# A change to a kernel

A Trainium2 kernel in Tile for eight cores. Each change is traced through the code before it is run; then its result is given, and at the end why.

## The reference

~~~python
import numpy as np
import jax
import jax.numpy as jnp
def _softmax(x, axis=-1):
    return jax.nn.softmax(x, axis=axis)
def _gelu(x):
    return jax.nn.gelu(x, approximate=True)
def _silu(x):
    return jax.nn.silu(x)
def _sigmoid(x):
    return jax.nn.sigmoid(x)
def _layernorm(x, axis=-1, eps=1e-5):
    m = jnp.mean(x, axis=axis, keepdims=True)
    v = jnp.var(x, axis=axis, keepdims=True)
    return (x - m) / jnp.sqrt(v + eps)
def _scatter_add(tgt, idx, src, axis=0):
    return tgt.at[idx].add(src)
def _segment_sum(src, seg, n):
    return jax.ops.segment_sum(src, seg, n)
kernel_name = 'mk_adj_preln_d1_adj_256_d006ec'
def setup_float32(seed: int = 0):
    np.random.seed(seed)
    _w = jnp.asarray
    def _rec_inputs():
        import jax
        import jax.numpy as jnp
        _gk = jax.random.key(0)
        x = -0.000929 + 1 * jax.random.normal(jax.random.fold_in(_gk, 1), (8192, 256), jnp.float32)
        _a = jax.random.bernoulli(jax.random.fold_in(_gk, 2), 0.00390625, (8192, 8192))
        _a = jnp.logical_or(_a, jnp.swapaxes(_a, -1, -2))
        _a = jnp.logical_or(_a, jnp.eye(8192, dtype=bool))
        _af = _a.astype(jnp.float32)
        _af = _af * jax.random.uniform(jax.random.fold_in(_gk, 3), (8192, 8192), jnp.float32, 0.05, 1)
        adj = _af
        return x, adj
    x, adj = _rec_inputs()
    def _L0_gnn_setup():
        import jax, jax.numpy as jnp
        import numpy as np
        N = 4096
        IN = 256
        H = 8
        D = 32
        ALPHA = 0.2
        key = jax.random.key(0)
        ks = jax.random.split(key, 9)
        xav = lambda k, sh: jax.random.normal(k, sh, jnp.float32) * np.float32(np.sqrt(2.0 / (sh[0] + sh[-1])))
        return {'x': jax.random.normal(ks[0], (N, IN), jnp.float32), 'adj_matrix': jax.random.uniform(ks[1], (N, N), jnp.float32), 'W': xav(ks[2], (H * D, IN)), 'We': xav(ks[3], (H, 1)), 'be': jnp.zeros((H,), jnp.float32), 'a_src': xav(ks[4], (H, D)), 'a_dst': xav(ks[5], (H, D)), 'Wr': xav(ks[6], (H * D, IN)), 'br': jnp.zeros((H * D,), jnp.float32)}
    _L0_gnn_all = _L0_gnn_setup()
    _L0_gnn_in = {k: v for k, v in _L0_gnn_all.items() if k in ('W', 'We', 'be', 'a_src', 'a_dst', 'Wr', 'br', )}
    del _L0_gnn_all
    return {
        "x": x,
        "adj": adj,
        "L0_gnn_W": _L0_gnn_in["W"],
        "L0_gnn_We": _L0_gnn_in["We"],
        "L0_gnn_be": _L0_gnn_in["be"],
        "L0_gnn_a_src": _L0_gnn_in["a_src"],
        "L0_gnn_a_dst": _L0_gnn_in["a_dst"],
        "L0_gnn_Wr": _L0_gnn_in["Wr"],
        "L0_gnn_br": _L0_gnn_in["br"],
    }
def reference_float32(x, adj, L0_gnn_W, L0_gnn_We, L0_gnn_be, L0_gnn_a_src, L0_gnn_a_dst, L0_gnn_Wr, L0_gnn_br):
    import jax
    import jax.numpy as jnp
    def _L0_gnn_ref(x, adj_matrix, W, We, be, a_src, a_dst, Wr, br):
        import jax, jax.numpy as jnp
        import numpy as np
        N = 4096
        IN = 256
        H = 8
        D = 32
        ALPHA = 0.2
        n = x.shape[0]
        h = (x @ W.T).reshape(n, H, D)
        s_src = jnp.einsum('nhd,hd->nh', h, a_src)
        s_dst = jnp.einsum('nhd,hd->nh', h, a_dst)
        attn = s_src[:, None, :] + s_dst[None, :, :]
        attn = attn + adj_matrix[:, :, None] * We[:, 0] + be
        mask = (adj_matrix > 0)[:, :, None]
        attn = jnp.where(mask, attn, -jnp.inf)
        attn = jax.nn.leaky_relu(attn, ALPHA)
        attn = jax.nn.softmax(attn, axis=1)
        h_out = jnp.einsum('ijh,jhd->ihd', attn, h).reshape(n, H * D)
        return h_out + x @ Wr.T + br
    h = jnp.maximum(_layernorm(x, axis=-1), 0.0)
    x = x + _L0_gnn_ref(h, adj, L0_gnn_W, L0_gnn_We, L0_gnn_be, L0_gnn_a_src, L0_gnn_a_dst, L0_gnn_Wr, L0_gnn_br)
    return x
_drawn_inputs = setup_float32
def setup_float32(seed=0):
    import zlib
    import numpy as np
    out = dict(_drawn_inputs(seed))
    spreads = {'L0_gnn_be': (0.0, 0.8), 'L0_gnn_br': (0.0, 0.1)}
    factors = {'L0_gnn_We': 4.996, 'L0_gnn_a_src': 3.188}
    for name, (base, spread) in spreads.items():
        noise = np.random.default_rng([zlib.crc32(name.encode()), seed]).standard_normal(out[name].shape)
        drawn = base * np.exp(spread * noise) if base else spread * noise
        out[name] = jnp.asarray(drawn.astype(out[name].dtype))
    for name, factor in factors.items():
        out[name] = (out[name] * factor).astype(out[name].dtype)
    return out
def setup_inputs():
    return {k: jnp.asarray(v).astype(jnp.bfloat16) for k, v in setup_float32(0).items()}
def reference(**inputs):
    out = reference_float32(**{k: v.astype(jnp.float32) for k, v in inputs.items()})
    return jax.tree.map(lambda v: v.astype(jnp.bfloat16), out)
~~~

## The kernel

This version passes the check below.

~~~python
import numpy as np
import ml_dtypes
import concourse.bass as bass
from concourse import mybir
from concourse.kernels.custom_comms.mesh import tile_mesh_allgather_device
BF = mybir.dt.bfloat16
F32 = mybir.dt.float32
U16 = mybir.dt.uint16
U32 = mybir.dt.uint32
I32 = mybir.dt.int32
A = mybir.AluOpType
AF = mybir.ActivationFunctionType
AX = mybir.AxisListType
H, D, C, NI, P = 8, 32, 256, 8, 128
RW = 272
TOFF = 264
KC = 2048
GROUP = [list(range(8))]
def input_shard_spec():
    s = ("core_a", "core_b", "hbm")
    return {"x": (s, None), "adj": (s, None)}
def kernel(tc, ins, outs):
    nc = tc.nc
    x, adj = ins["x"], ins["adj"]
    W, We, be = ins["L0_gnn_W"], ins["L0_gnn_We"], ins["L0_gnn_be"]
    a_src, a_dst = ins["L0_gnn_a_src"], ins["L0_gnn_a_dst"]
    Wr, br = ins["L0_gnn_Wr"], ins["L0_gnn_br"]
    out = outs[0]
    bf = ml_dtypes.bfloat16
    def rows(ap, s, r):
        return ap[s * 512:(s + 1) * 512, :].rearrange("(p r) c -> r p c", r=4)[r]
    with tc.sbuf_pool(name="const", bufs=1) as cp:
        ident = cp.tile([P, P], BF, name="ident")
        nc.sync.dma_start(ident[:], nc.inline_tensor(np.eye(P).astype(bf), name="c_ident")[:, :])
        blk = np.zeros((P, 2, H), np.float32)
        for t in range(2):
            for p in range(P):
                blk[p, t, (t * P + p) // D] = 1
        blkc = cp.tile([P, 2, H], BF, name="blkc")
        nc.scalar.dma_start(blkc[:], nc.inline_tensor(blk.astype(bf), name="c_blk")[:, :, :])
        ones1 = cp.tile([1, P], BF, name="ones1")
        nc.vector.memset(ones1[:], 1.0)
        wew = cp.tile([P, H], BF, name="wew")
        nc.sync.dma_start(wew[:], We[:, :].rearrange("h o -> o h").to_broadcast([P, H]))
        beb = cp.tile([P, H], BF, name="beb")
        nc.sync.dma_start(beb[:], be[:].unsqueeze(0).to_broadcast([P, H]))
        brr = cp.tile([1, C], BF, name="brr")
        nc.sync.dma_start(brr[:], br[:].unsqueeze(0))
        sres = cp.tile([P, NI, H], F32, name="sres")
        resid = cp.tile([P, NI, C], BF, name="resid")
        mine = cp.tile([P, NI, RW], BF, name="mine")
        HT = cp.tile([P, 16, 4, RW], BF, name="HT")
        key = [cp.tile([P, KC], F32, name=f"key{c}") for c in range(8192 // KC)]
        for c, k in enumerate(key):
            nc.gpsimd.iota(k[:].bitcast(I32), [[1, KC]], base=c * KC, channel_multiplier=0)
        zero = cp.tile([P, H, 33], BF, name="zero")
        nc.vector.memset(zero[:], 0.0)
        wkey = cp.tile([P, P], F32, name="wkey")
        nc.gpsimd.iota(wkey[:].bitcast(I32), [[1, P]], base=0, channel_multiplier=0)
        def const(name, arr, dt):
            t = cp.tile(list(arr.shape), dt, name=name)
            nc.gpsimd.dma_start(t[:], nc.inline_tensor(arr, name="c_" + name)[tuple([slice(None)] * arr.ndim)])
            return t
        pi = np.arange(P)
        jrev = const("jrev", np.eye(P)[::-1].astype(bf), BF)
        selw = np.zeros((P, 8, P), np.float32)
        for e in range(8):
            for l in range(4):
                cc, g = np.arange(l * 32, l * 32 + 32), np.arange(32)
                selw[e * 4 + l, e, cc] = 1
                selw[32 + l * 8 + e, e, cc] = -(31 - 2 * g)
                selw[64 + l * 8 + e, e, cc] = -1
                selw[96, e, cc] = -(g * g // 16 * 16)
                selw[97, e, cc] = -(g * g % 16)
        selw = const("selw", selw.astype(bf), BF)
        gcol = const("gcol", (pi % 32)[:, None].astype(np.float32), F32)
        OHs = cp.tile([P, 4, 4, 8, P], BF, name="OHs")
        rq = [cp.tile([P, 4, H, P], BF, name=f"rq{k}") for k in range(2)]
        segw = const("segw", np.repeat(np.arange(1, 65, dtype=np.float32)[None], P, 0), F32)
        rowb = const("rowb", np.stack([((it // 4) * 512 + pi * 4 + it % 4) * 64.0 - 1 for it in range(NI)], 1).astype(np.float32), F32)
        shl = cp.tile([P, NI, H], BF, name="shl")
        wd = cp.tile([P, H, P], BF, name="wd")
        for h in range(H):
            nc.vector.tensor_tensor(wd[:, h, :], ident[:], wew[:, h:h + 1].to_broadcast([P, P]), A.mult)
        adjw = adj[:, :].rearrange("r (s w) -> (r s) w", w=P)
        with tc.tile_pool(name="dr", bufs=1, space=bass.MemoryType.DRAM) as dr, \
                tc.sbuf_pool(name="wa", bufs=2) as wa:
            NC = 8192 // KC
            T = [{} for _ in range(NI)]
            def hi(ap, n):
                return ap.bitcast(BF).rearrange("p (e t) -> p e t", t=2)[:, :, 1]
            def lo(ap):
                return ap.bitcast(U16).rearrange("p (e t) -> p e t", t=2)[:, :, 0]
            def a_load(it):
                T[it]["at"] = []
                for c in range(NC):
                    at = wa.tile([P, KC], BF, name="at", bufs=4)
                    nc.sync.dma_start(at[:], rows(adj, it // 4, it % 4)[:, c * KC:(c + 1) * KC])
                    T[it]["at"].append(at)
            def a_key(it, c):
                nc.gpsimd.tensor_copy(hi(key[c][:], KC), T[it]["at"][c][:])
            def a_max(it, s):
                if s == 0:
                    T[it]["cand"] = wa.tile([P, 64, 8], F32, name="cand", bufs=1)
                c, o = divmod(s * P, KC)
                nc.vector.max(T[it]["cand"][:, s, :], key[c][:, o:o + P])
            def a_win(it):
                t = T[it]
                cand = t["cand"]
                fl = wa.tile([P, 64], F32, name="fl")
                nc.vector.scalar_tensor_tensor(
                    fl[:], cand[:].bitcast(BF).rearrange("p s (e t) -> p s e t", t=2)[:, :, 7, 1], 0.0, segw[:], A.is_gt, A.mult)
                f8 = wa.tile([P, 8], F32, name="f8")
                nc.vector.max(f8[:], fl[:])
                sg = wa.tile([P, 1], F32, name="sg")
                nc.vector.tensor_scalar(sg[:], f8[:, 0:1], 1.0, None, A.max)
                wix = wa.tile([P, 1], U32, name="wix")
                nc.vector.tensor_tensor(wix[:], sg[:], rowb[:, it:it + 1], A.add)
                so = wa.tile([P, 1], F32, name="so")
                nc.vector.tensor_scalar(so[:], sg[:], 1.0, 128.0, A.subtract, A.mult)
                win = wa.tile([P, P], BF, name="win")
                nc.gpsimd.indirect_dma_start(win[:], None, adjw, bass.IndirectOffsetOnAxis(ap=wix[:], axis=0))
                t["so"], t["win"] = so, win
                t["mk"] = wa.tile([P, P], F32, name="mk")
                t["cand2"] = wa.tile([P, 520], F32, name="cand2", bufs=1)
            def a_merge(it, s):
                t = T[it]
                cs = t["cand"][:, s * 4:(s + 1) * 4, :].rearrange("p a e -> p (a e)")
                m8 = t["mk"][:, s * 8:(s + 1) * 8]
                nc.vector.max(m8, cs)
                nc.vector.match_replace(t["cand2"][:, s * 32:(s + 1) * 32], m8, cs, 0.0)
            def a_left(it):
                t = T[it]
                nc.vector.tensor_copy(hi(wkey[:], P), t["win"][:])
                w8 = wa.tile([P, 8], F32, name="w8")
                nc.vector.max(w8[:], wkey[:])
                wk2 = wa.tile([P, P], F32, name="wk2")
                nc.vector.match_replace(wk2[:], w8[:], wkey[:], 0.0)
                c2 = t["cand2"][:, 512:520]
                nc.vector.max(c2, wk2[:])
                nc.vector.tensor_scalar(lo(c2), lo(c2), t["so"][:, 0:1], None, A.add)
                t["lk"] = wa.tile([P, 8], F32, name="lk")
                nc.vector.max(t["lk"][:], t["cand2"][:])
            with tc.sbuf_pool(name="pro", bufs=1) as pr, \
                    tc.tile_pool(name="prps", bufs=2, space=bass.MemoryType.PSUM) as pp:
                xs = pr.tile([P, NI, C], BF, name="xs")
                for it in range(NI):
                    (nc.sync, nc.scalar)[it % 2].dma_start(
                        xs[:, it, :], rows(x, it // 4, it % 4))
                wsb = pr.tile([P, 2, C], BF, name="wsb")
                nc.sync.dma_start(wsb[:], W[:, :].rearrange("(t p) c -> p t c", p=P))
                wrsb = pr.tile([P, 2, C], BF, name="wrsb")
                nc.scalar.dma_start(wrsb[:], Wr[:, :].rearrange("(t p) c -> p t c", p=P))
                acol = pr.tile([P, 2, 2], BF, name="acol")
                nc.sync.dma_start(acol[:, :, 0:1], a_dst[:, :].rearrange("(t h) d -> (h d) t", t=2).unsqueeze(2))
                nc.scalar.dma_start(acol[:, :, 1:2], a_src[:, :].rearrange("(t h) d -> (h d) t", t=2).unsqueeze(2))
                a_load(0)
                for c in range(NC):
                    if c < 2:
                        nc.scalar.activation(hi(key[c][:], KC), T[0]["at"][c][:], AF.Copy)
                    else:
                        a_key(0, c)
                rw = pr.tile([P, 2, C + 32], BF, name="rw")
                wrT = pr.tile([P, 2, C], BF, name="wrT")
                for src, dst in ((wsb, rw), (wrsb, wrT)):
                    pt = pp.tile([P, 2, C], BF, name="pt", tag="pt")
                    for ch in range(2):
                        for t in range(2):
                            nc.tensor.transpose(pt[:, ch, t * P:(t + 1) * P], src[:, t, ch * P:(ch + 1) * P], ident[:])
                    nc.vector.tensor_copy(dst[:, :, 0:C], pt[:])
                Am = pr.tile([P, 2, 2, H], BF, name="Am")
                for t in range(2):
                    for k in range(2):
                        nc.vector.tensor_tensor(Am[:, t, k, :], blkc[:, t, :],
                                                acol[:, t, k:k + 1].to_broadcast([P, H]), A.mult)
                for ch in range(2):
                    pa = pp.tile([P, 16], F32, name="pa")
                    for t in range(2):
                        nc.tensor.matmul(pa[:], wsb[:, t, ch * P:(ch + 1) * P], Am[:, t], start=t == 0, stop=t == 1)
                    nc.vector.tensor_copy(rw[:, ch, C:C + 16], pa[:])
                    nc.vector.tensor_tensor(rw[:, ch, C + 16:C + 32], pa[:], rw[:, ch, C:C + 16], A.subtract)
                st = pr.tile([P, NI, 6], F32, name="st")
                mv = pr.tile([P, NI, 2], F32, name="mv")
                rs = pr.tile([P, NI], F32, name="rs")
                nb = pr.tile([P, NI], F32, name="nb")
                for g in range(2):
                    for it in range(g * 4, g * 4 + 4):
                        nc.vector.bn_stats(st[:, it, :], xs[:, it, :])
                        nc.vector.bn_aggr(mv[:, it, :], st[:, it, :])
                    gs = slice(g * 4, g * 4 + 4)
                    nc.vector.tensor_scalar(rs[:, gs], mv[:, gs, 1], 1e-5, None, A.add)
                    nc.scalar.activation(rs[:, gs], rs[:, gs], AF.Sqrt)
                    nc.vector.reciprocal(rs[:, gs], rs[:, gs])
                    nc.vector.scalar_tensor_tensor(nb[:, gs], mv[:, gs, 0], -1.0, rs[:, gs], A.mult, A.mult)
                h0T = pr.tile([P, 2, NI, P], BF, name="h0T")
                nc.vector.memset(mine[:, :, 0:264].rearrange("p i (h e) -> p i h e", h=H)[:, :, :, D:D + 1], 1.0)
                for it in range(NI):
                    h0 = pr.tile([P, C], BF, name="h0", bufs=3)
                    nc.scalar.activation(h0[:], xs[:, it, :], AF.Relu, bias=nb[:, it:it + 1], scale=rs[:, it:it + 1])
                    pt = pp.tile([P, 2, P], BF, name="ph", tag="pt")
                    for ch in range(2):
                        nc.tensor.transpose(pt[:, ch, :], h0[:, ch * P:(ch + 1) * P], ident[:])
                    nc.vector.tensor_copy(h0T[:, :, it, :], pt[:])
                    ph = pp.tile([P, C + 32], F32, name="phh")
                    for ch in range(2):
                        nc.tensor.matmul(ph[:], h0T[:, ch, it, :], rw[:, ch, :], start=ch == 0, stop=ch == 1)
                    nc.scalar.activation(mine[:, it, 0:264].rearrange("p (h e) -> p h e", h=H)[:, :, 0:D],
                                         ph[:, 0:C].rearrange("p (h d) -> p h d", h=H), AF.Copy)
                    sv = pr.tile([P, 16], F32, name="sv", bufs=2)
                    nc.vector.tensor_copy(sv[:], ph[:, C + 16:C + 32])
                    nc.vector.tensor_tensor(sv[:], sv[:], ph[:, C:C + 16], A.add)
                    nc.vector.tensor_copy(mine[:, it, TOFF:TOFF + H], sv[:, 0:8])
                    nc.vector.tensor_tensor(sres[:, it, :], sv[:, 8:16], beb[:], A.add)
                    if it % 4 == 3:
                        g = it // 4
                        tile_mesh_allgather_device(
                            tc, HT[:].rearrange("p (R s) r c -> s p R (r c)", R=8)[g],
                            mine[:, g * 4:g * 4 + 4, :].rearrange("p i c -> p (i c)"), "R p f -> S p R f", replica_groups=GROUP)
                        if g == 0:
                            nc.gpsimd.memset(rq[0][96:P].rearrange("p q h n -> p (q h n)").bitcast(I32), 0x3F803F80)
                for it in range(NI):
                    pq = pp.tile([P, C], F32, name="pq", tag="pa")
                    for ch in range(2):
                        nc.tensor.matmul(pq[:], h0T[:, ch, it, :], wrT[:, ch, :], start=ch == 0, stop=False)
                    nc.tensor.matmul(pq[:], ident[:], xs[:, it, :], start=False, stop=False)
                    nc.tensor.matmul(pq[:], ones1[:], brr[:], start=False, stop=True)
                    nc.scalar.activation(resid[:, it, :], pq[:], AF.Copy)
            nc.gpsimd.memset(OHs[:].rearrange("p l q e n -> p (l q e n)").bitcast(F32), 0.0)
            nc.gpsimd.memset(rq[1][96:P].rearrange("p q h n -> p (q h n)").bitcast(I32), 0x3F803F80)
            nc.vector.tensor_copy(shl[:], sres[:])
            tab = dr.tile([8192, RW], BF, name="tab")
            for s in (0, 2, 4, 6, 8, 10, 12, 14, 1, 3, 5, 7, 9, 11, 13, 15):
                nc.scalar.dma_start(tab[s * 512:(s + 1) * 512, :].rearrange("(p r) c -> p r c", r=4), HT[:, s])
            psx = tc.tile_pool(name="ps", bufs=1, space=bass.MemoryType.PSUM)
            ps = psx.__enter__()
            wkx = tc.sbuf_pool(name="wk", bufs=2, reuse_waits="tile")
            wk = wkx.__enter__()
            def b_bits(it):
                t = T[it]
                mlo = lo(t["mk"][:])
                t1 = wk.tile([P, P], U16, name="t1")
                t2 = wk.tile([P, P], U16, name="t2")
                t3 = wk.tile([P, P], U16, name="t3")
                tg = wk.tile([P, 2, 4, 4, 8], BF, name="tg")
                nc.vector.tensor_scalar(t1[:], mlo, 5, 12, A.logical_shift_right, A.bitwise_and)
                nc.vector.tensor_scalar(t2[:], mlo, 3, None, A.bitwise_and)
                nc.vector.tensor_scalar(t3[:], mlo, 2, 31, A.logical_shift_right, A.bitwise_and)
                nc.vector.tensor_tensor(t1[:], t1[:], t2[:], A.add)
                nc.vector.tensor_copy(tg[:, 0].rearrange("p q l e -> p q e l"), t1[:].rearrange("p (q e l) -> p q e l", q=4, l=4))
                nc.vector.tensor_copy(tg[:, 1].rearrange("p q l e -> p q e l"), t3[:].rearrange("p (q e l) -> p q e l", q=4, l=4))
                t["tg"] = tg
                t["mb"] = wk.tile([P, P], BF, name="mb")
                nc.vector.tensor_scalar(t["mb"][:], hi(t["mk"][:], P), 0.0, -1e30, A.is_le, A.mult)
            def b_lix(it):
                t = T[it]
                t["lix"] = wk.tile([P, 8], U32, name="lix")
                nc.vector.tensor_copy(t["lix"][:], lo(t["lk"][:]))
                t["lmb"] = wk.tile([P, 8], F32, name="lmb")
                nc.vector.tensor_scalar(t["lmb"][:], hi(t["lk"][:], 8), 0.0, -1e30, A.is_le, A.mult)
            def b_tr(it):
                pg = ps.tile([P, 2, P], F32, name="pg", tag="pw", bufs=4)
                for k, m_ in ((0, jrev), (1, ident)):
                    nc.tensor.matmul(pg[:, k, :], T[it]["tg"][:, k].rearrange("p q l e -> p (q l e)"), m_[:],
                                     start=True, stop=True, skip_group_check=True)
                T[it]["pg"] = pg
            def b_pack(it):
                t = T[it]
                pg = t["pg"]
                pk = wk.tile([P, 32], F32, name="pk")
                pku = wk.tile([P, 32], U16, name="pku")
                pv = pg[:, 0, :].rearrange("p (e n) -> p e n", n=4)
                gT = wk.tile([P, 2, P], BF, name="gT")
                nc.vector.tensor_copy(gT[:, 0, :], pg[:, 1, :])
                nc.vector.scalar_tensor_tensor(gT[:, 1, :], gT[:, 0, :], -31.0, gT[:, 0, :], A.add, A.mult)
                nc.vector.tensor_scalar(pk[:], pv[:, :, 3], 16.0, None, A.mult)
                nc.vector.tensor_tensor(pk[:], pk[:], pv[:, :, 2], A.add)
                nc.vector.scalar_tensor_tensor(pk[:], pk[:], 16.0, pv[:, :, 1], A.mult, A.add)
                nc.vector.scalar_tensor_tensor(pku[:], pk[:], 16.0, pv[:, :, 0], A.mult, A.add)
                tgd = dr.tile([P, 32], U16, name="tgd", bufs=2)
                gd = dr.tile([2, P, P], BF, name="gd", bufs=2)
                nc.sync.dma_start(gd[:, :, :].rearrange("k p n -> p k n"), gT[:])
                nc.sync.dma_start(tgd[:, :], pku[:])
                t["tgd"], t["gd"] = tgd, gd
            def b_bcast(it):
                t = T[it]
                tagB = wk.tile([P, 4, 8, 32], U16, name="tagB", bufs=3)
                gB = wk.tile([P, 4, 8, P], BF, name="gB", bufs=1)
                for l in range(4):
                    nc.sync.dma_start(gB[l * 32:(l + 1) * 32], t["gd"][0].rearrange("(q l e) n -> l q (e n)", l=4, e=8)[l].unsqueeze(0).to_broadcast([32, 4, 8 * P]))
                for l in range(4):
                    nc.sync.dma_start(tagB[l * 32:(l + 1) * 32], t["tgd"][:, :].rearrange("(q l e) n -> l q (e n)", l=4, e=8)[l].unsqueeze(0).to_broadcast([32, 4, 256]))
                t["tagB"], t["gB"] = tagB, gB
            def b_rq(it):
                t = T[it]
                rqt = rq[it % 2]
                for k in range(2):
                    for q in range(4):
                        nc.sync.dma_start(rqt[32 + 32 * k:64 + 32 * k, q], t["gd"][k, q * 32:(q + 1) * 32, :].unsqueeze(1).to_broadcast([32, H, P]))
            def b_px(it):
                t = T[it]
                t["y"] = wk.tile([P, 136, H], F32, name="y", bufs=1)
                t["px"] = [ps.tile([P, 64, H], F32, name=f"px{b}") for b in range(2)]
            def b_px2(it, b, k):
                t = T[it]
                mhi = hi(t["mk"][:], P)
                px = t["px"][b]
                if k == 0:
                    nc.tensor.matmul(px[:], ident[:], t["mb"][:, b * 64:(b + 1) * 64].unsqueeze(2).to_broadcast([P, 64, H]),
                                     start=True, stop=False)
                elif k <= 1:
                    nc.tensor.matmul(px[:], ident[:], shl[:, it, :].unsqueeze(1).to_broadcast([P, 64, H]),
                                     start=False, stop=False)
                else:
                    for h in range((k - 2) * 4, (k - 1) * 4):
                        nc.tensor.matmul(px[:, :, h], wd[:, h, :], mhi[:, b * 64:(b + 1) * 64], start=False, stop=False)
            def b_oh(it):
                t = T[it]
                gf = t["gB"][:].rearrange("p q e n -> p (q e n)")
                nc.vector.tensor_scalar(gf, gf, gcol[:, 0:1], None, A.is_equal)
                for l in range(4):
                    nc.sync.dma_start(OHs[l * 32:(l + 1) * 32, l], t["gB"][l * 32:(l + 1) * 32])
            def b_t(it, q, k):
                t = T[it]
                for e in range(k, k + 1):
                    sr = q * 8 + e
                    for l in range(4):
                        sl = sr * 4 + l
                        nc.tensor.matmul_sparse(t["px"][sl // 64][:, sl % 64, :], OHs[:, l, q, e, :], t["tagB"][:, q, e, :],
                                                HT[:, sr // 2, :, TOFF:TOFF + H], start=False, stop=sl % 64 == 63)
            def b_left(it):
                t = T[it]
                G = wk.tile([P, 8, RW], BF, name="G", bufs=1)
                for k in range(8):
                    nc.gpsimd.indirect_dma_start(G[:, k, :], None, tab[:, :], bass.IndirectOffsetOnAxis(ap=t["lix"][:, k:k + 1], axis=0))
                t["G"] = G
            def b_xl(it):
                t = T[it]
                G = t["G"]
                xl = wk.tile([P, 8, H], F32, name="xl")
                lhi = hi(t["lk"][:], 8)
                nc.gpsimd.tensor_tensor(xl[:], lhi.unsqueeze(2).to_broadcast([P, 8, H]), wew[:].unsqueeze(1).to_broadcast([P, 8, H]), A.mult)
                nc.gpsimd.tensor_tensor(xl[:], xl[:], sres[:, it, :].unsqueeze(1).to_broadcast([P, 8, H]), A.add)
                nc.gpsimd.tensor_tensor(xl[:], xl[:], t["lmb"][:].unsqueeze(2).to_broadcast([P, 8, H]), A.add)
                nc.gpsimd.tensor_tensor(xl[:], xl[:], G[:, :, TOFF:TOFF + H], A.add)
                t["xl"] = xl
            def b_yl(it):
                t = T[it]
                nc.vector.scalar_tensor_tensor(t["y"][:, 128:136, :], t["xl"][:], 0.2, t["xl"][:], A.mult, A.max)
            def b_relu(it, b):
                t = T[it]
                nc.scalar.activation(t["y"][:, b * 64:(b + 1) * 64, :], t["px"][b][:], AF.Relu, scale=0.8)
            def b_y(it, b):
                t = T[it]
                yy = t["y"][:, b * 64:(b + 1) * 64, :]
                nc.vector.scalar_tensor_tensor(yy, t["px"][b][:], 0.2, yy, A.mult, A.add)
            def b_m(it):
                t = T[it]
                t["m"] = wk.tile([P, H], F32, name="m")
                nc.vector.tensor_reduce(t["m"][:], t["y"][:].rearrange("p s h -> p h s"), AX.X, A.max)
            def b_z(it):
                t = T[it]
                t["z"] = wk.tile([P, 136, H], BF, name="z", bufs=1)
                nc.vector.tensor_tensor(t["z"][:], t["y"][:], t["m"][:].unsqueeze(1).to_broadcast([P, 136, H]), A.subtract)
            def b_exp(it):
                t = T[it]
                t["pr"] = wk.tile([P, 136, H], BF, name="pr", bufs=1)
                nc.scalar.activation(t["pr"][:], t["z"][:], AF.Exp)
            def b_pT(it):
                t = T[it]
                t["ptp"] = ps.tile([P, H, P], BF, name="ptp", tag="pw", bufs=4)
                for h in range(H):
                    nc.tensor.transpose(t["ptp"][:, h, :], t["pr"][:, 0:128, h], ident[:])
            def b_pTc(it):
                t = T[it]
                pT = wk.tile([P, H, P], BF, name="pT", bufs=1)
                nc.vector.tensor_copy(pT[:], t["ptp"][:])
                for q in range(4):
                    nc.sync.dma_start(rq[it % 2][0:32, q], pT[q * 32:(q + 1) * 32])
            def b_gp(it):
                t = T[it]
                t["GP"] = wk.tile([P, 8, H, 33], BF, name="GP", bufs=1)
                nc.gpsimd.tensor_tensor(t["GP"][:], t["G"][:, :, 0:264].rearrange("p k (h e) -> p k h e", h=H),
                                        t["pr"][:, 128:136, :].unsqueeze(3).to_broadcast([P, 8, H, 33]), A.mult)
            def c_start(it):
                t = T[it]
                t["po"] = ps.tile([P, H, 33], F32, name="po", bufs=2)
                nc.tensor.matmul(t["po"][:], ident[:], zero[:], start=True, stop=False)
            def c_left(it, k):
                nc.tensor.matmul(T[it]["po"][:], ident[:], T[it]["GP"][:, k], start=False, stop=False)
            def c_sel(it, u):
                t = T[it]
                sr, hg = divmod(u, 2)
                q, e = divmod(sr, 8)
                pw = ps.tile([P, 4, P], F32, name="pw", tag="pw", bufs=4)
                nc.tensor.matmul(pw[:], selw[:, e, :], rq[it % 2][:, q, hg * 4:hg * 4 + 4, :], start=True, stop=True)
                t["pw", u] = pw
            def c_act(it, u):
                t = T[it]
                t["wt", u] = wk.tile([P, 4, P], BF, name="wt", bufs=4)
                nc.scalar.activation(t["wt", u][:], t["pw", u][:], AF.Relu)
            def c_mm(it, u):
                t = T[it]
                sr, hg = divmod(u, 2)
                q, e = divmod(sr, 8)
                for hh in range(4):
                    h = hg * 4 + hh
                    nc.tensor.matmul_sparse(t["po"][:, h, :], t["wt", u][:, hh, :], t["tagB"][:, q, e, :],
                                            HT[:, sr // 2, :, h * 33:h * 33 + 33], start=False,
                                            stop=sr == 31 and h == H - 1)
            def d_fin(it):
                t = T[it]
                po = t["po"]
                rec = wk.tile([P, H], F32, name="rec")
                nc.vector.reciprocal(rec[:], po[:, :, D])
                o1 = wk.tile([P, H, D], F32, name="o1", bufs=1)
                nc.vector.tensor_tensor(o1[:], po[:, :, 0:D], rec[:].unsqueeze(2).to_broadcast([P, H, D]), A.mult)
                res = wk.tile([P, C], BF, name="res")
                nc.vector.tensor_tensor(res[:], o1[:].rearrange("p h d -> p (h d)"), resid[:, it, :], A.add)
                t["res"] = res
            def d_out(it):
                every = wk.tile([P, 8, C], BF, name="every", bufs=1)
                tile_mesh_allgather_device(tc, every[:], T[it]["res"][:], "R p f -> S p R f", replica_groups=GROUP)
                T[it]["every"] = every
            def d_store(it):
                nc.sync.dma_start(out[:, :].rearrange("(R s p r) c -> s r p R c", R=8, s=2, r=4)[it // 4, it % 4], T[it]["every"][:])
            ET = mybir.EngineType
            with tc.manual_schedule(engines={ET.PE, ET.DVE, ET.Activation, ET.SP, ET.Pool}):
                ev = {}
                def at_(u, f, *a):
                    ev.setdefault(int(u), []).append((f, a))
                for m in range(NI):
                    A0, B0, D0 = 64 * (m - 2), 64 * (m - 1), 64 * (m + 1)
                    if m:
                        at_(max(A0 - 62, -155 + m), a_load, m)
                        for c in range(NC):
                            at_(max(A0 + (-36, -35, -22, -5)[c], -150), a_key, m, c)
                    for s in range(64):
                        at_(A0 - 14 + s * 0.57, a_max, m, s)
                    at_(A0 + 23, a_win, m)
                    for s in range(16):
                        at_(A0 + 24 + s * 0.64, a_merge, m, s)
                    at_(A0 + 35, b_bits, m)
                    at_(A0 + 36, a_left, m)
                    at_(A0 + 37, b_lix, m)
                    at_(A0 + 39, b_tr, m)
                    at_(A0 + 41, b_pack, m)
                    at_(B0 - (0 if m else 26), b_left, m)
                    at_(B0 - 18, b_bcast, m)
                    at_(B0 - 10, b_oh, m)
                    at_(B0 - (4 if m else 20), b_px, m)
                    for b in range(2):
                        for k in range(4):
                            at_(B0 - (4 if m else 20) + (b * 4 + k) * 0.8, b_px2, m, b, k)
                    at_(B0 + (1 if m else -17), b_rq, m)
                    for q in range(4):
                        for k in range(8):
                            at_(B0 + 4 + 8 * q + k if m else B0 - 8 + (8 * q + k) * 0.35, b_t, m, q, k)
                    S0 = B0
                    at_(S0 + 24, b_xl, m)
                    at_(S0 + 36, b_yl, m)
                    at_(S0 + 38, b_relu, m, 0)
                    at_(S0 + 39, b_relu, m, 1)
                    at_(S0 + 41, b_y, m, 0)
                    at_(S0 + 42, b_y, m, 1)
                    at_(S0 + 43, b_m, m)
                    at_(S0 + 44, b_z, m)
                    at_(S0 + 51, b_exp, m)
                    at_(S0 + 52, b_gp, m)
                    at_(S0 + 54, b_pT, m)
                    at_(S0 + 56, b_pTc, m)
                    at_(D0 + 3, d_fin, m)
                    at_(D0 + 17, d_out, m)
                    at_(D0 + 40, d_store, m)
                for U in range(-160, 64 * (NI + 1) + 2):
                    n, u = divmod(U, 64)
                    c = 0 <= n < NI
                    if c:
                        if u == 0:
                            c_start(n)
                            c_sel(n, 0)
                            c_sel(n, 1)
                        c_act(n, u)
                    for f, a in ev.get(U, []):
                        f(*a)
                    if c:
                        if u % 2 == 0 and u + 2 < 64:
                            c_sel(n, u + 2)
                            c_sel(n, u + 3)
                        if u:
                            c_mm(n, u - 1)
                        if 30 <= u < 38:
                            c_left(n, u - 30)
                        if u == 63:
                            c_mm(n, u)
            wkx.__exit__(None, None, None)
            psx.__exit__(None, None, None)
~~~

## The check

Each version is built for the chip and then run in the instruction-level simulator with its race detector on. The run must end, and the outputs must be finite and agree with the reference within bounds. A version can fail by a data race, a semaphore race, a deadlock, NaN or inf, wrong values, a read of memory that it has not written, or a refusal by the build. The simulator fills memory that was never written with NaN and refuses most reads of bytes that still belong to an earlier tile. Tile gives a tile its slot at its first write; tiles of one tag take their slots in the order in which the code first writes them, while other ready work may be reordered; a deadlock over slots is found when the kernel is built.

## Change 1, to the kernel above

~~~diff
--- before.py
+++ after.py
@@ -229,6 +229,9 @@
             nc.gpsimd.memset(rq[1][96:P].rearrange("p q h n -> p (q h n)").bitcast(I32), 0x3F803F80)
             nc.vector.tensor_copy(shl[:], sres[:])
             tab = dr.tile([8192, RW], BF, name="tab")
+            a_load(1)
+            for c in range(NC):
+                nc.scalar.activation(hi(key[c][:], KC), T[1]["at"][c][:], AF.Copy)
             for s in (0, 2, 4, 6, 8, 10, 12, 14, 1, 3, 5, 7, 9, 11, 13, 15):
                 nc.scalar.dma_start(tab[s * 512:(s + 1) * 512, :].rearrange("(p r) c -> p r c", r=4), HT[:, s])
             psx = tc.tile_pool(name="ps", bufs=1, space=bass.MemoryType.PSUM)
@@ -430,7 +433,7 @@
                     ev.setdefault(int(u), []).append((f, a))
                 for m in range(NI):
                     A0, B0, D0 = 64 * (m - 2), 64 * (m - 1), 64 * (m + 1)
-                    if m:
+                    if m > 1:
                         at_(max(A0 - 62, -155 + m), a_load, m)
                         for c in range(NC):
                             at_(max(A0 + (-36, -35, -22, -5)[c], -150), a_key, m, c)
~~~

### Trace

1. Diff inventory.
 - Hunk 1, after `tab = dr.tile(...)`: adds `a_load(1)`, which makes four `at` tiles (tag `at`, bufs=4, [128, 2048] bf16) loaded on SP, and four ScalarE Copy activations from `T[1]["at"][c]` into `hi(key[c][:], KC)`. No PSUM and no new tag.
 - Hunk 2: `if m:` becomes `if m > 1:`, so the scheduled `a_load` and four `a_key` calls for m=1 disappear.

2. Can the early `a_load(1)` get its slots? `at` has 4 slots, and `a_load(0)` fills all 4. Their readers are two ScalarE activations (c=0,1) and two Pool `a_key(0, c)` calls (c=2,3), all written in the prologue. Each slot is freed once its one reader has run, and none of those readers waits for tile 1. The next user is `a_load(2)` at max(0-62, -153) = -62, after the new activations. No cycle forms, and the SBUF total does not grow.

3. Are the new activations legal? The input is bf16 in SBUF and the output is bf16 in SBUF at every second element, 2-byte aligned. The Trainium skill's SBUF page asks for starts at a multiple of the element size, and odd bf16 offsets satisfy that. The index halves come from `nc.gpsimd.iota(k[:].bitcast(I32), ...)` and stay untouched. The names `NC`, `T` and `hi` are in scope.

4. Are the writes ordered? `key[c]` is a tracked `const` tile. Earlier writers are the iota and the tile-0 key writes; the new ScalarE write is a later write of the same bytes, so semaphores order it after them. Later DVE reads in `a_max` are ordered after it. This rules out a data race, but the order enforced is program order, which leads to the next question.

5. Who reads tile 0's keys, and when? `key` is one set of four [128, 2048] tiles with no tile index: `key = [cp.tile(...) for c in range(8192 // KC)]`. The only reader is `nc.vector.max(T[it]["cand"][:, s, :], key[c][:, o:o + P])` in `a_max`. For m=0, A0 = 64*(0-2) = -128, so `a_max(0, s)` is placed at -142 + 0.57s: s=0 at -142, s=32 at about -123, s=63 at about -106. All 64 calls are issued inside the manual schedule, which starts after the inserted lines. No `a_max` call precedes it.

6. Old order: for m=1, A0 = -64, and `a_key(1, 0..3)` stood at max(-100, -150) = -100, -99, -86 and -69. The last tile-0 read at -106 came before the first of those, so tile 0 was consumed first.

7. New order: tile 0 is written into `key[0..3]` in the prologue, then tile 1 overwrites all four high halves, then `a_max(0, 0)` reads. By program-order tracking, every tile-0 read is a read of the second write. Thus `T[0]["cand"]` holds the top 8 per 128-column window of row tile 1, with tile 1's weights and columns.

8. Tile 1 for comparison: `a_max(1, s)` runs at -78 to about -42, and `a_key(2, 0)` sits at max(-36, -150) = -36. The keys still hold tile 1, so tile 1 is right. Tiles 2 to 7 keep their old schedule.

9. What follows for tile 0? `a_win(0)` picks a window from the wrong `cand`, but `rowb[:, 0]` addresses tile 0's own row, so `wix` stays within that row's 64 windows and in bounds. `a_merge` and `b_bits` produce valid column indices from tile 1. `px` adds tile 1's edge weights to `shl[:, 0]`, tile 0's source scores. Softmax runs over another row's neighbours, all finite, with at least one positive edge because each row has its diagonal. No NaN or out-of-range index arises.

10. Is the difference visible? With about 1/128 density, a row has some 64 neighbours, and two distinct rows share almost none. The attention sum for rows with it=0, 128 rows per core or an eighth of the output, averages unrelated `h` vectors, with scores sharpened by the 4.996 factor. Only the residual terms remain right for those rows.

11. Weighing: slots, operands and ordering close cleanly. The overwrite of `key` before the first `a_max(0, s)` is certain on every schedule, since the tracked dependences enforce it. The forecast is finite but wrong values in the first row tile of each core.

Verdict before the run: it gives wrong values (chance of passing: 3 in 100).

### Result

The version gave wrong values.

~~~text
AssertionError: relative error 3.858802e-02 > 2e-2
assert 0.03858801846307425 < 0.02
~~~

## Trying a fix

Step 7 found it: tile 1's keys replace tile 0's before `a_max(0, s)` reads them, hence 3.858802e-02 against 2e-2. With the single `key` set, a repair must put those 64 reads ahead of the new activations. Moving them keeps every line of the change; a second `key` set would cost 32 KiB per partition.

~~~diff
--- before.py
+++ after.py
@@ -230,4 +230,6 @@
             nc.vector.tensor_copy(shl[:], sres[:])
             tab = dr.tile([8192, RW], BF, name="tab")
+            for s in range(64):
+                a_max(0, s)
             a_load(1)
             for c in range(NC):
@@ -438,5 +440,5 @@
                         for c in range(NC):
                             at_(max(A0 + (-36, -35, -22, -5)[c], -150), a_key, m, c)
-                    for s in range(64):
+                    for s in range(64 if m else 0):
                         at_(A0 - 14 + s * 0.57, a_max, m, s)
                     at_(A0 + 23, a_win, m)
~~~

All 64 `a_max(0, s)` calls now precede the writes of tile 1's keys, so Tile makes those writes wait for the reads. `cand` keeps its single buffer: `a_win(0)` and `a_merge(0, s)` read it before `a_max(1, 0)` needs the slot at -78. No tile is added, so space is unchanged. The small risk is the reads' move out of the manual schedule, where VectorE waits only for tile 0's keys; no cycle is visible. Chance of passing: 91 in 100.

The patched version passed the check.

The run confirms that the order of reads and key writes was the fault; the patched version was not run on a chip. The patch cures it and keeps every line of the change. It gives up the scheduled placing of tile 0's reads, for which ScalarE's new copies now wait. Another place to mend is the copies themselves, scheduled on ScalarE after -106 and before `a_max(1, 0)` at -78 (not run). No run tested either hunk alone.

## Why change 1 failed

Tile's tracked dependences keep the written order of any two accesses to the same bytes of a tile of which at least one is a write, so a read sees the last write before it, whichever row tile that write belongs to. The rule comes from Tile, and the single `key` set from the code. Before the change, the scheduled `a_key(1, c)` calls stood behind the last tile-0 read. A chip would follow the same enforced order and give the same wrong rows (not run).

The trace in hindsight. The forecast was right. Steps 5 to 7 decided it, and they hold. The failing run was built, ended and reached the comparison of values, which agrees with what steps 2, 3, 4 and 9 say of slots, operands, ordering and finite values. Which rows were wrong is not printed, so step 10's one-eighth share stays an inference from the code. The patched version passed with the reads moved and the change otherwise intact, which bears out step 7 and the slot count of step 2.

To carry over. When a write to a buffer shared by successive tiles is moved earlier, list every read of the previous tile's contents and check that each is issued before the moved write; Tile's dependences keep the written order, not the intended one.
